# A change to a kernel

A Trainium2 kernel in raw Bass. Each change is traced through the code before it is run; then its result is given, and at the end why.

## The inputs

From the reference program:

~~~python
kernel_name = 'mk_flamingo_gated_d1_seqx_r2_c4f081'
~~~

The reference program's inputs, by name, type and shape:

~~~text
x: float32 [8, 100, 1024]
ctx_512: float32 [8, 722, 256]
g_xattn: float32 [1]
g_ffn: float32 [1]
L0_xattn_Wq: float32 [1024, 1024]
L0_xattn_Wkv_expand: float32 [2048, 256]
L0_xattn_Wout: float32 [1024, 1024]
L0_ffn_w1: float32 [4096, 1024]
L0_ffn_w2: float32 [1024, 4096]
~~~

## The kernel

This version passes the check below. Parts that the changes do not touch are left out, as marked.

~~~python
from contextlib import ExitStack
import concourse.bass as bass
from concourse import mybir
# ... lines 4 to 10 stand in the diff
P = 128
B, S, H = 8, 100, 1024
L = 256
HD = 64
F = 4096
N = B * S
HALF = N // 2
HB = B // 2
KC = H // P
LC = L // P
FC = F // P
LN_EPS = 1e-5
# ... lines 23 to 54 stand in the diff
        k_T = region_h[:, 2 * N:4 * N].rearrange("p (r t) -> p r t", r=2)
        v_rows = region_h[0:S, 4 * N:4 * N + 2 * B * P].rearrange("p (r b f) -> p r b f", r=2, b=B)
        xc_rows = region_h[0:S, 0:HB * H].rearrange("p (b f) -> p b f", b=HB)
        xi_rows = region_h[0:S, HB * H:HB * H + H].bitcast(I16).rearrange("p (r f) -> p r f", r=2)
# ... lines 59 to 61 left out
        NSM = 3
# ... lines 63 to 66 left out
        region_c = sb("region_c", [P, LC * N], F32)
        ctx_sb = region_c[:].rearrange("p (c t) -> p c t", c=LC)
# ... lines 69 to 78 left out
        diag = sb("diag", [S, 2, HALF], F32)
        ident = sb("ident", [P, P], F32)
        ident_b = sb("ident_b", [P, P], BF16)
        ones = sb("ones", [P, P], F32)
# ... lines 83 to 88 stand in the diff
        srcp = sb("srcp", [S, 2, HB], F32)
        gates = sb("gates", [P, 2], F32)
# ... lines 91 to 130 stand in the diff
            p, i = divmod(n, NTILE)
            return (0, 12, 22, 34)[p] + i // (PER, PER, PER, 2)[p]
        tiles_of = {}
# ... lines 134 to 136 left out
        LAST_SLOT = slot_of(NT - 1)
# ... lines 138 to 154 left out
                        10: [("root", 1)], 12: [("round", 4)], 13: [("round", 5)], 14: [("xq", 4)],
                        15: [("round", 6)], 16: [("xq", 5)], 17: [("round", 7)], 18: [("xq", 6)], 19: [("xq", 7)],
                        20: [("d", 1)]}
# ... lines 158 to 180 stand in the diff
                    sp.dma_start(stage[:, n % NSTAGE, :], (w1, w2)[p // 2][i]).then_inc(stage_in[n % NSTAGE], 16)
            for half in range(2):
                for o in range(KC):
                    u = KC * half + o
                    sp.wait_ge(y_added, u + 1)
                    sp.dma_start(out_t[o, :, half * HALF:(half + 1) * HALF], y_sb[:, u % 2, :])\
                        .then_inc(y_out[u % 2], 16)
            for r in range(2):
                sp.wait_ge(y_out[r], 16 * KC)
        @block.gpsimd
        def _(pool):
            pool.memset(ident[:], 0.0).then_inc(pool_own, 1)
            pool.memset(ident_b[:], 0.0).then_inc(pool_own, 1)
            pool.memset(mask[:], 0.0).then_inc(pool_own, 1)
            pool.memset(ones[:], 1.0).then_inc(consts_made, 1)
            pool.wait_ge(pool_own, 3)
            for m in (ident, ident_b):
                pool.affine_select(out=m[:], in_=m[:], compare_op=ALU.not_equal, fill=1.0, base=0,
                                   pattern=[[-1, P]], channel_multiplier=1).then_inc(consts_made, 1)
            pool.affine_select(out=mask[:], in_=mask[:], compare_op=ALU.is_ge, fill=NEG, base=0,
                               pattern=[[-1, S]], channel_multiplier=1).then_inc(consts_made, 1)
            def round_tile(n):
# ... lines 203 to 206 left out
                    pool.wait_ge(scale_done, p // 2 + 1)
                if t >= NWI:
# ... lines 209 to 214 stand in the diff
                    pool.wait_ge(max_done, s + 1)
                    nc.gpsimd.tensor_tensor(sm[:, r], sm[:, r], smax[:, s % 2, :].to_broadcast([S, HB, S]),
                                            ALU.subtract).then_inc(shifted, 1)
                tiles = [n for n in tiles_of.get(s, []) if n // NTILE % 2 == 1]
                for n in tiles[0:1]:
                    round_tile(n)
                if s < NGROUP:
# ... lines 222 to 227 stand in the diff
                pool.wait_ge(s_out, half + 1)
                for j in range(FC):
# ... lines 230 to 232 left out
                    nc.gpsimd.tensor_tensor(h, h, s_bc, ALU.mult).then_inc(h_mul, 1)
        @block.scalar
# ... lines 235 to 258 stand in the diff
                w = stage[:, n % NSTAGE, :]
# ... lines 260 to 272 stand in the diff
                    act.wait_ge(p_turned, g + 1)
                    if g >= 2:
                        act.wait_ge(pv_done, g - 1)
                    nc.scalar.copy(pT[:, g % 2, :], bank[5 + g % 2][0:S, 0:HALF]).then_inc(pT_out, 1)
# ... lines 277 to 289 stand in the diff
                        abs_tile(n)
            def centre(n):
                act.wait_ge(mean_done, n + 1)
                if n == 0:
                    act.wait_ge(pv_done, NGROUP)
                if n == HB:
                    act.wait_ge(xi_done, HB)
                for t in range(2):
                    ins = nc.scalar.activation(xc_rows[:, n % HB, t * 512:(t + 1) * 512],
                                               bank[3 + 2 * (n % 2) + t][0:S, :], ACT.Identity,
                                               bias=tiny[:, 7, n:n + 1])
                ins.then_inc(xc_done, 1)
            def ln2_root(half):
                act.wait_ge(ln2_var, half + 1)
                hs = slice(half * HB, (half + 1) * HB)
                root(tiny[:, 1, hs], tiny[:, 0, hs]).then_inc(ln2_sd, 1)
            def round_x(n):
# ... lines 307 to 309 left out
                nc.scalar.activation(xi_rows[:, n % 2, :], xc_rows[:, n % HB, :], ACT.Copy,
                                     scale=tiny[:, 5, n:n + 1]).then_inc(xi_done, 1)
            def copy_xq(n):
                act.wait_ge(xq_turned, n + 1)
                src = bank[7][:, 0:KC * S // 2].bitcast(BF16).rearrange("p (c t) -> p c t", c=KC)
                nc.scalar.copy(xq_T[:, :, n * S:(n + 1) * S], src).then_inc(xq_out, 1)
            def copy_d(half):
                act.wait_ge(d_done, half + 1)
                nc.scalar.copy(d_bc[:, half, :], bank[7][:, 0:HALF]).then_inc(d_out, 1)
            def gelu(half, j):
# ... lines 320 to 323 left out
                elif q == 0:
                    act.wait_ge(o_done, 2 * KC)
                nc.scalar.activation(h_ring[:, q % HSLOTS, :], bank[q % 3][:, 0:HALF], ACT.Gelu).then_inc(h_done, 1)
            def round_h(q):
# ... lines 328 to 332 left out
                nc.scalar.copy(hint[:, q % 2, :], h_ring[:, q % HSLOTS, :]).then_inc(h_int, 1)
            def copy_s(half):
# ... lines 335 to 340 left out
                nc.scalar.copy(e_bc[:, half, :], bank[4][:, 0:HALF]).then_inc(s_out, 1)
# ... lines 342 to 367 left out
        def _(dve):
            count = [0]
            def link(ins):
                count[0] += 1
                ins.then_inc(dve_own, 1)
                dve.wait_ge(dve_own, count[0])
            def masked_(ins):
                ins.then_inc(masked, 1)
                dve.wait_ge(masked, s + 1)
            def inv_root(hs):
                ve, sd, r, t = (tiny[:, i, hs] for i in range(4))
                link(nc.vector.reciprocal(r, sd))
                link(nc.vector.tensor_tensor(t, r, r, ALU.mult))
# ... lines 381 to 407 stand in the diff
                nc.vector.tensor_copy(v_rows[:, c % 2, half * HB:(half + 1) * HB, :],
                                      bank[u % 3][0:S, :].rearrange("p (b f) -> p b f", b=HB)).then_inc(v_out, 1)
            def clip_tile(n):
                p, i = divmod(n, NTILE)
                t = p // 2 * NTILE + i
                dve.wait_ge(w_int, t + 1)
                if t == 0:
                    dve.wait_ge(tr1_done, 2 * KC)
                if t == NTILE:
                    dve.wait_ge(proj_done, UNITS * KC)
                wq = (w1_q, w2_q)[p // 2]
                dst = wq[:, i] if p < 2 else wq[:, i // 4, i % 4 * KC:(i % 4 + 1) * KC]
                nc.vector.tensor_scalar(dst, wint[:, t % NWI, :].rearrange("p (k m) -> p k m", k=KC), 1.0, -1.0,
                                        ALU.min, ALU.max, saturate=False).then_inc(w_quant, 1)
            def sum_columns(w):
                dve.wait_ge(abs_done, NTILE * (w + 1))
                nc.vector.tensor_reduce(wtot[:, w, 0:1], wsum[:, w, :], AX.X, ALU.add).then_inc(sums_done, 1)
            def finish_scale(w):
                dve.wait_ge(tot_done, w + 1)
                link(nc.vector.tensor_scalar(wtot[:, w, 1:2], bank[7][:, 0:1], 1.0 / (F * H), Q_EPS,
                                             ALU.mult, ALU.max))
# ... lines 429 to 443 stand in the diff
                    dve.wait_ge(consts_made, 4)
                if s >= NSM:
                    dve.wait_ge(p_turned, s - NSM + 1)
                masked_(nc.vector.tensor_tensor(sm[:, r], bank[3 + s % 2][0:S, 0:HALF].rearrange("p (b k) -> p b k", b=HB),
                                             mask[:].unsqueeze(1).to_broadcast([S, HB, S]), ALU.add))
# ... lines 449 to 454 stand in the diff
                if s in SUM_SLOT:
                    sum_columns(SUM_SLOT[s])
                dve.wait_ge(exp_done, s + 1)
                link(nc.vector.tensor_reduce(ssum[:, s % 2, :], sm[:, r], AX.X, ALU.add))
                if s >= 2:
                    dve.wait_ge(normed, s - 1)
                nc.vector.reciprocal(srcp[:, s % 2, :], ssum[:, s % 2, :]).then_inc(rcp_done, 1)
            def gated_add(u):
                half, o = divmod(u, KC)
# ... lines 464 to 472 stand in the diff
                for t in range(2):
                    last = nc.vector.bn_stats(bn[:, n, t, :], bank[3 + 2 * (n % 2) + t][0:S, :])
                link(last)
                link(nc.vector.bn_aggr(mv[:, n, :], bn[:, n, :, :]))
                nc.vector.tensor_scalar(tiny[:, 7, n:n + 1], mv[:, n, 0:1], -1.0, None, ALU.mult).then_inc(mean_done, 1)
            def ln2_absmax(n):
                dve.wait_ge(xc_done, n + 1)
                link(nc.vector.tensor_reduce(tiny[:, 4, n:n + 1], xc_rows[:, n % HB, :], AX.X, ALU.max,
                                             apply_absolute_value=True))
            def ln2_var_step(half):
                hs = slice(half * HB, (half + 1) * HB)
                nc.vector.tensor_scalar(tiny[:, 0, hs], mv[:, hs, 1], LN_EPS, None, ALU.add).then_inc(ln2_var, 1)
            def ln2_scales(half):
                hs = slice(half * HB, (half + 1) * HB)
# ... lines 487 to 492 left out
                nc.vector.scalar_tensor_tensor(k, t, Q_MAX, r, ALU.mult, ALU.mult).then_inc(k_done, 1)
# ... lines 494 to 497 left out
            def spread(r, v):
                return nc.vector.tensor_tensor(diag[:, r, :].rearrange("p (b k) -> p b k", b=HB),
                                               ident[0:S, 0:S].unsqueeze(1).to_broadcast([S, HB, S]),
                                               v.to_broadcast([S, HB, S]), ALU.mult)
            def cast_x(n):
                dve.wait_ge(xi_done, n + 1)
# ... lines 504 to 517 stand in the diff
                    ln2_stats(o - 1)
                if 2 <= o <= 5:
# ... lines 520 to 525 left out
                    cast_x(1)
                if o == 6:
# ... lines 528 to 534 stand in the diff
                dve.wait_ge(f1_done, q + 1)
                if q % FC == 0:
                    dve.wait_ge(d_out, q // FC + 1)
                nc.vector.tensor_tensor(bank[q % 3][:, 0:HALF], bank[q % 3][:, 0:HALF], d_bc[:, q // FC, :], ALU.mult)\
                    .then_inc(f1_scaled, 1)
            def run_max(g):
# ... lines 541 to 543 left out
                if g % (FC // HG) == 0:
                    if g:
                        dve.wait_ge(run_turned, 1)
                    nc.vector.tensor_reduce(run, h, AX.X, ALU.max, apply_absolute_value=True).then_inc(run_done, 1)
# ... lines 548 to 551 left out
            def cast_h(q):
                dve.wait_ge(h_int, q + 1)
                half, j = divmod(q, FC)
                if q == 0:
                    dve.wait_ge(xq_turned, B)
# ... lines 557 to 588 left out
            for u in range(2 * KC):
# ... lines 590 to 601 left out
                dve.wait_ge(y_scaled, u + 1)
                nc.vector.tensor_tensor(y, y, x2_T[:, o, half * HALF:(half + 1) * HALF], ALU.add).then_inc(y_added, 1)
# ... lines 604 to 650 stand in the diff
                for b in range(HB):
                    t = slice((half * HB + b) * S, (half * HB + b + 1) * S)
                    last = nc.tensor.matmul(bank[3 + g % 2][0:S, b * S:(b + 1) * S], q_T[rows, c % 2, t],
                                            k_T[rows, c % 2, t], start=True, stop=True)
                last.then_inc(scores_done, 1)
            def turn_p(g):
# ... lines 657 to 659 left out
                for b in range(HB):
                    last = nc.tensor.transpose(bank[5 + g % 2][0:S, b * S:(b + 1) * S], sm[:, g % NSM, b, :],
                                               ident[0:S, 0:S])
                last.then_inc(p_turned, 1)
            def weigh_v(g):
                c, half, h = g // 4, g // 2 % 2, g % 2
# ... lines 666 to 672 stand in the diff
                    last = nc.tensor.matmul(bank[7][HD * h:HD * (h + 1), b * S:(b + 1) * S],
                                            v_rows[:, c % 2, half * HB + b, HD * h:HD * (h + 1)],
# ... lines 675 to 698 stand in the diff
                    pe.wait_ge((masked, pT_out)[n], NGROUP)
                else:
                    pe.wait_ge(xc_done, n - 1)
                for c in range(KC):
                    last = nc.tensor.transpose(bank[3 + 2 * (n % 2) + c // 4][0:S, c % 4 * P:(c % 4 + 1) * P],
                                               x2_T[:, c, n * S:(n + 1) * S], ident[:])
                last.then_inc(x2_turned, 1)
            def turn_xq(n):
# ... lines 707 to 714 left out
                for c in range(KC):
                    last = nc.tensor.transpose(out[:, c * S:(c + 1) * S], xb_rows[:, n % 2, c * P:(c + 1) * P],
                                               ident_b[0:S, 0:S])
                last.then_inc(xq_turned, 1)
# ... lines 719 to 723 left out
            def hidden(q):
                half, j = divmod(q, FC)
                if q < 3:
                    pe.wait_ge(x2_out, 2 * KC)
# ... lines 728 to 733 left out
                for k in range(KC):
                    last = nc.tensor.matmul(bank[q % 3][:, 0:HALF], w1_q[:, j, k, :],
                                            xq_T[:, k, half * HALF:(half + 1) * HALF],
                                            start=(k == 0), stop=(k == KC - 1))
                last.then_inc(f1_done, 1)
            def turn_run(half):
                pe.wait_ge(run_done, FC // HG * (half + 1))
                for b in range(HB):
                    last = nc.tensor.transpose(bank[3][0:S, b * P:(b + 1) * P], run[:, b * S:(b + 1) * S], ident[:])
                last.then_inc(run_turned, 1)
# ... lines 744 to 748 left out
            def output(u):
# ... lines 750 to 759 left out
                for k in range(FC):
                    last = nc.tensor.matmul(bank[q % 3][:, 0:HALF], w2_q[:, o, k, :], hq[half][:, k, :],
                                            start=(k == 0), stop=(k == FC - 1))
# ... lines 763 to 786 stand in the diff
                    turn_x2(o)
                if o in (6, 7):
# ... lines 789 to 803 left out
def kernel(x, ctx_512, g_xattn, g_ffn, L0_xattn_Wq, L0_xattn_Wkv_expand, L0_xattn_Wout, L0_ffn_w1, L0_ffn_w2):
# ... lines 805 to 807 left out
    def a(v):
        return np.asarray(v)
    x, ctxs = a(x), a(ctx_512)
    def tiles(w):
        o, i = w.shape
        return w.reshape(o // P, P, i // P, P).transpose(0, 3, 2, 1)
    wkv = a(L0_xattn_Wkv_expand)
    arrays = {
# ... lines 816 to 823 stand in the diff
        "g_ffn": np.broadcast_to(a(g_ffn).reshape(1, 1), (P, 1)),
    }
    arrays["w1"] = arrays["w1"].reshape(FC, P, H)
# ... lines 827 to 830 left out
    out = nc.dram_tensor("out_t", (KC, P, N), F32, kind="ExternalOutput").ap()
# ... lines 832 to 835 left out
~~~

## The check

Each version is built for the chip and then run in the instruction-level simulator with its race detector on. The run must end, and the outputs must be finite and agree with the reference within bounds. A version can fail by a data race, a semaphore race, a deadlock, NaN or inf, wrong values, a read of memory that it has not written, or a refusal by the build. The simulator fills memory that was never written with NaN and refuses most reads of bytes that still belong to an earlier tile.

## Change 1, to the kernel above

~~~diff
--- before.py
+++ after.py
@@ -4,7 +4,9 @@
 F32 = mybir.dt.float32
 BF16 = mybir.dt.bfloat16
 F8 = mybir.dt.float8e4
+F16 = mybir.dt.float16
 I16 = mybir.dt.int16
+I32 = mybir.dt.int32
 ALU = mybir.AluOpType
 ACT = mybir.ActivationFunctionType
 AX = mybir.AxisListType
@@ -23,32 +25,40 @@
 Q_EPS = 1e-5
 Q_MAX = 127.0
 NEG = -3.0e38
+TINY = 1e-30
+EXPONENT = 0x7F800000
+TOP = 2.0 ** 14
+XN_SCALE = 2.0 ** 10
 NSTAGE = 4
 NTILE = FC
 NWI = 3
+NJOB = 2 * KC
 HG = 4
 HSLOTS = FC + HG
 NGROUP = 4 * KC
-def flamingo_layer(nc, x_tok, x_t, ctx_t, wqkv, wout, w1, w2, g_attn, g_ffn, out_t):
+def flamingo_layer(nc, x_tok, x_t, ctx_t, wq, wkv, wv, wout, w1, w2, g_attn, g_ffn, out_t):
     with ExitStack() as ctx:
         def sb(name, shape, dt):
             return ctx.enter_context(nc.sbuf_tensor(name, shape, dt))
         def sem(name):
             return ctx.enter_context(nc.semaphore(name))
         region_x = sb("region_x", [P, KC * N], F32)
-        xn_T = region_x[:].rearrange("p (c t) -> p c t", c=KC)
-        x2_T = xn_T
+        xn_T = region_x[:].bitcast(F16).rearrange("p (s c t) -> p s c t", s=2, c=KC)
+        x2_T = region_x[:].rearrange("p (c t) -> p c t", c=KC)
         region_aw = sb("region_aw", [P, max(KC * N + KC * H, HSLOTS * HALF)], F32)
-        attn_T = region_aw[:, 0:KC * N].rearrange("p (c t) -> p c t", c=KC)
-        wout_sb = region_aw[:, KC * N:KC * N + KC * H].rearrange("p (o k m) -> p o k m", o=KC, k=KC)
+        attn_T = region_aw[:, 0:KC * N].bitcast(F16).rearrange("p (s c t) -> p s c t", s=2, c=KC)
+        wout_p = region_aw[:, KC * N:KC * N + KC * H].bitcast(F16).rearrange("p (s o f) -> p s o f", s=2, o=KC)
+        wv_all = region_aw[:, 0:LC * H]
         h_ring = region_aw[:, 0:HSLOTS * HALF].rearrange("p (s t) -> p s t", s=HSLOTS)
         region_w1 = sb("region_w1", [P, B * H], F32)
         x_rows = region_w1[0:S, :].rearrange("p (b f) -> p b f", b=B)
         w1_q = region_w1[:].bitcast(F8).rearrange("p (j k m) -> p j k m", j=FC, k=KC)
         hq_b = region_w1[:, 0:FC * HALF // 2].bitcast(BF16).rearrange("p (j t) -> p j t", j=FC)
         region_w2 = sb("region_w2", [P, B * H], F32)
-        QKV_COLS = (KC + 2 * LC) * P
-        wqkv_sb = region_w2[:, 0:2 * QKV_COLS].rearrange("p (r k m) -> p r k m", r=2, m=P)
+        wq_raw = region_w2[:, 0:2 * H].rearrange("p (r f) -> p r f", r=2)
+        wkv_sb = region_w2[:, 2 * H:3 * H].rearrange("p (r k m) -> p r k m", r=2, m=P)
+        wq_p = region_w2[:, 3 * H:5 * H].bitcast(F16).rearrange("p (r s f) -> p r s f", r=2, s=2)
+        wout_raw = region_w2[:, 5 * H:8 * H].rearrange("p (r f) -> p r f", r=3)
         w2_q = region_w2[:].bitcast(F8).rearrange("p (o k m) -> p o k m", o=KC, k=FC)
         region_h = sb("region_h", [P, FC * HALF // 2], F32)
         q_T = region_h[:, 0:2 * N].rearrange("p (r t) -> p r t", r=2)
@@ -83,6 +93,8 @@
         mask = sb("mask", [S, S], F32)
         bn = sb("bn", [S, B, 2, 6], F32)
         mv = sb("mv", [S, B, 2], F32)
+        sums = sb("sums", [S, 2, B], F32)
+        scratch = region_aw[0:S, LC * H:LC * H + H]
         tiny = sb("tiny", [S, 8, B], F32)
         smax = sb("smax", [S, 2, HB], F32)
         ssum = sb("ssum", [S, 2, HB], F32)
@@ -91,40 +103,52 @@
         gt = sb("gt", [P, 2], F32)
         wsum = sb("wsum", [P, 2, NTILE], F32)
         wtot = sb("wtot", [P, 2, 4], F32)
+        wm = sb("wm", [P, NJOB + 2], F32)
+        wg = sb("wg", [P, NJOB + 2], F32)
+        ws = sb("ws", [P, NJOB + 1], F32)
+        wi = sb("wi", [P, NJOB + 1], F32)
         bank = [ctx.enter_context(nc.psum_tensor(f"bank{i}", [P, 512], F32)) for i in range(8)]
         x_in = [sem(f"x_in{b}") for b in range(B)]
-        ctx_in, g_in, wout_in, xT_in = (sem(n) for n in ("ctx_in", "g_in", "wout_in", "xT_in"))
+        ctx_in, g_in, xT_in = (sem(n) for n in ("ctx_in", "g_in", "xT_in"))
         y_out = [sem(f"y_out{r}") for r in range(2)]
-        wqkv_in = [sem(f"wqkv_in{r}") for r in range(2)]
+        wq_in = [sem(f"wq_in{r}") for r in range(2)]
+        wkv_in = [sem(f"wkv_in{r}") for r in range(2)]
+        wout_in = [sem(f"wout_in{r}") for r in range(3)]
+        wm_done, wg_done, ws_done, w_hi, w_lo, attn_lo, xn_hi, xn_lo, ln1_act, wv_in, v_wm, v_wg, v_ws, act_own = (
+            sem(n) for n in ("wm_done", "wg_done", "ws_done", "w_hi", "w_lo", "attn_lo", "xn_hi", "xn_lo",
+                             "ln1_act", "wv_in", "v_wm", "v_wg", "v_ws", "act_own"))
         stage_in = [sem(f"stage_in{r}") for r in range(NSTAGE)]
-        (consts_made, dve_own, act_own, pool_own, ln1_var, ln1_sd, x_normed, tr1_done, xn_act, xn_dve,
+        (consts_made, dve_own, pool_own, ln1_var, ln1_sd, x_normed, tr1_done,
          proj_done, qk_out, v_out, scores_done, masked, max_done, shifted, exp_done, rcp_done, normed,
          p_turned, pT_out, pv_done, attn_out, abs_done, sums_done, tot_done, scale_done, w_int, w_quant,
          o_done, x2_out, x2_turned, mean_done, xc_done, ln2_var, ln2_sd, k_done, xi_done, xb_done, xq_turned,
          xq_out, d_diag, d_done, d_out, f1_done, f1_scaled, h_done, run_done, run_turned, se_diag, se_done,
          s_out, h_mul, h_int, hq_done, f2_done, y_scaled, y_added, gate_done) = (sem(n) for n in (
-            "consts_made", "dve_own", "act_own", "pool_own", "ln1_var", "ln1_sd", "x_normed", "tr1_done",
-            "xn_act", "xn_dve", "proj_done", "qk_out", "v_out", "scores_done", "masked", "max_done", "shifted",
+            "consts_made", "dve_own", "pool_own", "ln1_var", "ln1_sd", "x_normed", "tr1_done",
+            "proj_done", "qk_out", "v_out", "scores_done", "masked", "max_done", "shifted",
             "exp_done", "rcp_done", "normed", "p_turned", "pT_out", "pv_done", "attn_out", "abs_done",
             "sums_done", "tot_done", "scale_done", "w_int", "w_quant", "o_done", "x2_out", "x2_turned",
             "mean_done", "xc_done", "ln2_var", "ln2_sd", "k_done", "xi_done", "xb_done", "xq_turned", "xq_out",
             "d_diag", "d_done", "d_out", "f1_done", "f1_scaled", "h_done", "run_done", "run_turned", "se_diag",
             "se_done", "s_out", "h_mul", "h_int", "hq_done", "f2_done", "y_scaled", "y_added", "gate_done"))
         UNITS = 6
-        SLOT_UNITS = [(0,), (1,), (2, 3), (4, 5)]
+        SLOT_UNITS = [(0, 1), (2, 3), (4,), (5,)]
         def proj_bank_free(e, u):
             if u < 3:
-                if u == 0:
-                    e.wait_ge(xn_act, KC)
-                    e.wait_ge(xn_dve, KC)
                 return
             c, i = divmod(u - 3, UNITS)
-            if c >= KC:
-                e.wait_ge(x2_out, u - 3 - KC * UNITS + 1)
-            elif i < 4:
-                e.wait_ge(qk_out, 4 * c + i + 1)
+            if i in (2, 3):
+                e.wait_ge(v_out, 2 * c + i - 1)
             else:
-                e.wait_ge(v_out, 2 * c + i - 3)
+                e.wait_ge(qk_out, 4 * c + (i if i < 2 else i - 2) + 1)
+        job_slot = {4 * (c - 2): c for c in range(2, KC)} | {9 + 2 * o: KC + o for o in range(KC)}
+        ORDER = [0, 1] + [job_slot[t] for t in sorted(job_slot)]
+        AT = {job: n for n, job in enumerate(ORDER)}
+        def job_data(job):
+            if job < KC:
+                return wq_raw[:, job % 2], wq_p[:, job % 2], wq_in[job % 2], 16 * (job // 2 + 1)
+            o = job - KC
+            return wout_raw[:, o % 3], wout_p[:, :, o], wout_in[o % 3], 16 * (o // 3 + 1)
         NT = 4 * NTILE
         PER = 3
         def slot_of(n):
@@ -158,23 +182,40 @@
         block = ctx.enter_context(nc.Block())
         @block.sync
         def _(sp):
-            for b in range(HB):
+            def load_wq(c):
+                if c >= 2:
+                    sp.wait_ge(w_lo, AT[c - 2] + 1)
+                sp.dma_start(wq_raw[:, c % 2], wq[c]).then_inc(wq_in[c % 2], 16)
+            def load_wkv(c):
+                if c >= 2:
+                    sp.wait_ge(proj_done, UNITS * (c - 2) + 4)
+                sp.dma_start(wkv_sb[:, c % 2], wkv[c]).then_inc(wkv_in[c % 2], 16)
+            def load_wout(o):
+                if o >= 3:
+                    sp.wait_ge(w_lo, AT[KC + o - 3] + 1)
+                sp.dma_start(wout_raw[:, o % 3], wout[o]).then_inc(wout_in[o % 3], 16)
+            load_wkv(0)
+            sp.dma_start(ctx_sb[:], ctx_t).then_inc(ctx_in, 16)
+            for b in range(2):
                 sp.dma_start(x_rows[:, b, :], x_tok[b]).then_inc(x_in[b], 16)
-            sp.dma_start(ctx_sb[:], ctx_t).then_inc(ctx_in, 16)
-            sp.dma_start(wqkv_sb[:, 0], wqkv[0]).then_inc(wqkv_in[0], 16)
-            for b in range(HB, B):
+            load_wq(0)
+            for b in range(2, B):
                 sp.dma_start(x_rows[:, b, :], x_tok[b]).then_inc(x_in[b], 16)
-            sp.dma_start(wqkv_sb[:, 1], wqkv[1]).then_inc(wqkv_in[1], 16)
+            load_wq(1)
+            load_wkv(1)
+            sp.dma_start(wv_all, wv).then_inc(wv_in, 16)
             sp.dma_start(gates[:, 0:1], g_attn).then_inc(g_in, 16)
             sp.dma_start(gates[:, 1:2], g_ffn).then_inc(g_in, 16)
+            load_wq(2)
+            load_wq(3)
             for s in range(LAST_SLOT + 1):
-                if s % 4 == 0 and 2 <= s // 4 + 1 < KC:
-                    c = s // 4 + 1
-                    sp.wait_ge(proj_done, UNITS * (c - 1))
-                    sp.dma_start(wqkv_sb[:, c % 2], wqkv[c]).then_inc(wqkv_in[c % 2], 16)
-                if 12 <= s < 12 + KC:
-                    o = s - 12
-                    sp.dma_start(wout_sb[:, o], wout[o]).then_inc(wout_in, 16)
+                c, i = s // 4 + 2, s % 4
+                if i == 2 and c < KC:
+                    load_wkv(c)
+                if i == 3 and c + 2 < KC:
+                    load_wq(c + 2)
+                if s >= 6 and s % 2 == 0 and (s - 6) // 2 < KC:
+                    load_wout((s - 6) // 2)
                 for n in tiles_of.get(s, []):
                     p, i = divmod(n, NTILE)
                     stage_free(sp, n)
@@ -209,6 +250,16 @@
                     pool.wait_ge(w_quant, t - NWI + 1)
                 nc.gpsimd.tensor_scalar(wint[:, t % NWI, :], stage[:, n % NSTAGE, :], wtot[:, p // 2, 2:3], 0.0,
                                         ALU.mult, ALU.add).then_inc(w_int, 1)
+            def spread_max(job):
+                n = AT[job]
+                pool.wait_ge(wm_done, n + 1)
+                nc.gpsimd.partition_all_reduce(wg[:, job:job + 1], wm[:, job:job + 1], P,
+                                               bass.bass_isa.ReduceOp.max).then_inc(wg_done, 1)
+            spread_max(0)
+            spread_max(1)
+            pool.wait_ge(v_wm, 1)
+            nc.gpsimd.partition_all_reduce(wg[:, NJOB:NJOB + 2], wm[:, NJOB:NJOB + 2], P,
+                                           bass.bass_isa.ReduceOp.max).then_inc(v_wg, 1)
             for s in range(LAST_SLOT + 1):
                 if s < NGROUP:
                     r = s % NSM
@@ -222,6 +273,8 @@
                     pool.wait_ge(rcp_done, s + 1)
                     nc.gpsimd.tensor_tensor(sm[:, r], sm[:, r], srcp[:, s % 2, :].to_broadcast([S, HB, S]),
                                             ALU.mult).then_inc(normed, 1)
+                if s in job_slot:
+                    spread_max(job_slot[s])
                 for n in tiles[1:]:
                     round_tile(n)
             for half in range(2):
@@ -235,24 +288,44 @@
         def _(act):
             def root(dst, src):
                 return nc.scalar.activation(dst, src, ACT.Sqrt)
-            for half in range(2):
+            def ln1_sums(b):
+                act.wait_ge(x_in[b], 16)
+                if b > 1:
+                    act.wait_ge(ln1_act, b // 2)
+                nc.scalar.activation(scratch, x_rows[:, b, :], ACT.Copy, accum_out=sums[:, 0, b:b + 1])\
+                    .then_inc(act_own, 1)
+                act.wait_ge(act_own, b // 2 * 2 + 1)
+                nc.scalar.mul(tiny[:, 7, b:b + 1], sums[:, 0, b:b + 1], -1.0 / H).then_inc(act_own, 1)
+                act.wait_ge(act_own, b // 2 * 2 + 2)
+                nc.scalar.activation(scratch, x_rows[:, b, :], ACT.Square, bias=tiny[:, 7, b:b + 1],
+                                     accum_out=sums[:, 1, b:b + 1]).then_inc(ln1_act, 1)
+            def ln1_root(half):
                 act.wait_ge(ln1_var, half + 1)
                 root(tiny[:, 1, half * HB:(half + 1) * HB], tiny[:, 0, half * HB:(half + 1) * HB]).then_inc(ln1_sd, 1)
-            for half in range(2):
-                for c in range(0, KC, 2):
-                    act.wait_ge(tr1_done, half * KC + c + 1)
-                    nc.scalar.copy(xn_T[:, c, half * HALF:(half + 1) * HALF], bank[c][:, 0:HALF]).then_inc(xn_act, 1)
-            act.wait_ge(g_in, 32)
-            nc.scalar.activation(gt[:], gates[:], ACT.Tanh).then_inc(gate_done, 1)
+            def copy_xn(m):
+                half, c = divmod(m, KC)
+                act.wait_ge(tr1_done, m + 1)
+                nc.scalar.copy(xn_T[:, 0, c, half * HALF:(half + 1) * HALF], bank[3 + m % 5][:, 0:HALF])\
+                    .then_inc(xn_hi, 1)
+            def split_hi(job):
+                raw, pair, _, _ = job_data(job)
+                act.wait_ge(ws_done, AT[job] + 1)
+                if 2 <= job < KC:
+                    act.wait_ge(proj_done, UNITS * (job - 1))
+                nc.scalar.activation(pair[:, 0], raw, ACT.Copy, scale=ws[:, job:job + 1]).then_inc(w_hi, 1)
             def copy_unit(c, i):
                 u = UNITS * c + i
                 half = i % 2
                 act.wait_ge(proj_done, u + 1)
-                dst = (q_T, k_T)[i // 2]
                 if c >= 2:
                     act.wait_ge(scores_done, 4 * (c - 1))
-                nc.scalar.mul(dst[:, c % 2, half * HALF:(half + 1) * HALF], bank[u % 3][:, 0:HALF],
-                              (HD ** -0.5, 1.0)[i // 2]).then_inc(qk_out, 1)
+                t = slice(half * HALF, (half + 1) * HALF)
+                if i < 2:
+                    ins = nc.scalar.copy(k_T[:, c % 2, t], bank[u % 3][:, 0:HALF])
+                else:
+                    ins = nc.scalar.activation(q_T[:, c % 2, t], bank[u % 3][:, 0:HALF], ACT.Copy,
+                                               scale=wi[:, c:c + 1])
+                ins.then_inc(qk_out, 1)
             def abs_tile(n):
                 p, i = divmod(n, NTILE)
                 stage_wait(act, n)
@@ -260,13 +333,29 @@
                 if p // 2 * NTILE + i > 0:
                     act.wait_ge(abs_done, p // 2 * NTILE + i)
                 nc.scalar.activation(w, w, ACT.Abs, accum_out=wsum[:, p // 2, i:i + 1]).then_inc(abs_done, 1)
-            for i in range(4):
-                copy_unit(0, i)
+            ln1_sums(1)
+            copy_unit(0, 0)
+            copy_unit(0, 1)
+            ln1_sums(3)
+            ln1_root(0)
+            split_hi(0)
+            ln1_sums(5)
+            for m in range(KC):
+                copy_xn(m)
+            ln1_sums(7)
+            copy_unit(0, 4)
+            ln1_root(1)
+            for m in range(KC, 2 * KC):
+                copy_xn(m)
+            split_hi(1)
+            copy_unit(0, 5)
+            act.wait_ge(g_in, 32)
+            nc.scalar.activation(gt[:], gates[:], ACT.Tanh).then_inc(gate_done, 1)
             for s in range(LAST_SLOT + 1):
                 c = s // 4 + 1
                 if c < KC:
                     for i in SLOT_UNITS[s % 4]:
-                        if i < 4:
+                        if i not in (2, 3):
                             copy_unit(c, i)
                 if 1 <= s <= NGROUP:
                     g = s - 1
@@ -277,13 +366,17 @@
                 if 3 <= s <= NGROUP + 1 and s % 2 == 1:
                     q = (s - 3) // 2
                     act.wait_ge(pv_done, 2 * q + 2)
-                    nc.scalar.copy(attn_T[:, q // 2, (q % 2) * HALF:(q % 2 + 1) * HALF], bank[7][:, 0:HALF])\
-                        .then_inc(attn_out, 1)
+                    if q == 0:
+                        act.wait_ge(v_ws, 1)
+                    nc.scalar.activation(attn_T[:, 0, q // 2, (q % 2) * HALF:(q % 2 + 1) * HALF], bank[7][:, 0:HALF],
+                                         ACT.Copy, scale=ws[:, NJOB:NJOB + 1]).then_inc(attn_out, 1)
                 if s < NGROUP:
                     act.wait_ge(shifted, s + 1)
                     nc.scalar.activation(sm[:, s % NSM], sm[:, s % NSM], ACT.Exp).then_inc(exp_done, 1)
-                if s == 26:
-                    act.wait_ge(proj_done, UNITS * (KC - 1) + 2)
+                if s - 1 in job_slot:
+                    split_hi(job_slot[s - 1])
+                if s == 28:
+                    act.wait_ge(proj_done, UNITS * KC)
                     act.dma_start(x2_T, x_t).then_inc(xT_in, 16)
                 for n in tiles_of.get(s, []):
                     if n // NTILE % 2 == 0:
@@ -381,27 +474,76 @@
                 link(nc.vector.tensor_tensor(t, t, ve, ALU.mult))
                 link(nc.vector.tensor_scalar(t, t, -0.5, 1.5, ALU.mult, ALU.add))
                 link(nc.vector.tensor_tensor(r, r, t, ALU.mult))
-            for half in range(2):
+            def largest(job):
+                raw, _, arrived, value = job_data(job)
+                dve.wait_ge(arrived, value)
+                nc.vector.tensor_reduce(wm[:, job:job + 1], raw, AX.X, ALU.max, apply_absolute_value=True)\
+                    .then_inc(wm_done, 1)
+            def power_below(v):
+                link(nc.vector.tensor_scalar(v, v, TINY, None, ALU.max))
+                link(nc.vector.tensor_scalar(v.bitcast(I32), v.bitcast(I32), EXPONENT, None, ALU.bitwise_and))
+            def scale(job):
+                dve.wait_ge(wg_done, AT[job] + 1)
+                g = wg[:, job:job + 1]
+                power_below(g)
+                link(nc.vector.reciprocal(ws[:, job:job + 1], g))
+                if job < KC:
+                    nc.vector.tensor_scalar(wi[:, job:job + 1], g, HD ** -0.5 / (TOP * XN_SCALE), None, ALU.mult)
+                else:
+                    if job == KC:
+                        dve.wait_ge(gate_done, 1)
+                    link(nc.vector.tensor_scalar(wi[:, job:job + 1], g, 1.0 / TOP, wi[:, NJOB:NJOB + 1],
+                                                 ALU.mult, ALU.mult))
+                    nc.vector.tensor_tensor(wi[:, job:job + 1], wi[:, job:job + 1], gt[:, 0:1], ALU.mult)
+                nc.vector.tensor_scalar(ws[:, job:job + 1], ws[:, job:job + 1], TOP, None, ALU.mult).then_inc(ws_done, 1)
+            def split_lo(job):
+                raw, pair, _, _ = job_data(job)
+                dve.wait_ge(w_hi, AT[job] + 1)
+                nc.vector.scalar_tensor_tensor(pair[:, 1], raw, ws[:, job:job + 1], pair[:, 0],
+                                               ALU.mult, ALU.subtract).then_inc(w_lo, 1)
+            def v_magnitudes():
+                dve.wait_ge(ctx_in, 16)
+                dve.wait_ge(wv_in, 16)
+                nc.vector.tensor_reduce(wm[:, NJOB:NJOB + 1], region_c[:], AX.X, ALU.max, apply_absolute_value=True)
+                nc.vector.tensor_reduce(wm[:, NJOB + 1:NJOB + 2], wv_all, AX.X, ALU.max, apply_absolute_value=True)\
+                    .then_inc(v_wm, 1)
+            def attn_scale():
+                dve.wait_ge(v_wg, 1)
+                g = wg[:, NJOB:NJOB + 1]
+                link(nc.vector.scalar_tensor_tensor(g, g, float(L), wg[:, NJOB + 1:NJOB + 2], ALU.mult, ALU.mult))
+                power_below(g)
+                link(nc.vector.reciprocal(ws[:, NJOB:NJOB + 1], g))
+                nc.vector.tensor_scalar(wi[:, NJOB:NJOB + 1], g, 1.0 / TOP, None, ALU.mult)
+                nc.vector.tensor_scalar(ws[:, NJOB:NJOB + 1], ws[:, NJOB:NJOB + 1], TOP, None, ALU.mult)\
+                    .then_inc(v_ws, 1)
+            def ln1_stats(b):
+                dve.wait_ge(x_in[b], 16)
+                for t in range(2):
+                    last = nc.vector.bn_stats(bn[:, b, t, :], x_rows[:, b, t * 512:(t + 1) * 512])
+                link(last)
+                link(nc.vector.bn_aggr(mv[:, b, :], bn[:, b, :, :]))
+            def ln1_norm(half):
                 hs = slice(half * HB, (half + 1) * HB)
-                for b in range(half * HB, (half + 1) * HB):
-                    dve.wait_ge(x_in[b], 16)
-                    for t in range(2):
-                        last = nc.vector.bn_stats(bn[:, b, t, :], x_rows[:, b, t * 512:(t + 1) * 512])
-                    link(last)
-                    link(nc.vector.bn_aggr(mv[:, b, :], bn[:, b, :, :]))
-                nc.vector.tensor_scalar(tiny[:, 0, hs], mv[:, hs, 1], LN_EPS, None, ALU.add).then_inc(ln1_var, 1)
+                even, odd = (slice(half * HB + i, (half + 1) * HB, 2) for i in range(2))
+                nc.vector.tensor_scalar(tiny[:, 7, even], mv[:, even, 0], -1.0, None, ALU.mult)
+                nc.vector.tensor_scalar(tiny[:, 0, even], mv[:, even, 1], LN_EPS, None, ALU.add)
+                dve.wait_ge(ln1_act, HB // 2 * (half + 1))
+                nc.vector.tensor_scalar(tiny[:, 0, odd], sums[:, 1, odd], 1.0 / H, LN_EPS, ALU.mult, ALU.add)\
+                    .then_inc(ln1_var, 1)
                 dve.wait_ge(ln1_sd, half + 1)
                 inv_root(hs)
+                link(nc.vector.tensor_scalar(tiny[:, 2, hs], tiny[:, 2, hs], XN_SCALE, None, ALU.mult))
                 for b in range(half * HB, (half + 1) * HB):
-                    nc.vector.tensor_scalar(x_rows[:, b, :], x_rows[:, b, :], mv[:, b, 0:1], tiny[:, 2, b:b + 1],
-                                            ALU.subtract, ALU.mult).then_inc(x_normed, 1)
-            for half in range(2):
-                for c in range(1, KC, 2):
-                    dve.wait_ge(tr1_done, half * KC + c + 1)
-                    nc.vector.tensor_copy(xn_T[:, c, half * HALF:(half + 1) * HALF], bank[c][:, 0:HALF])\
-                        .then_inc(xn_dve, 1)
+                    nc.vector.tensor_scalar(x_rows[:, b, :], x_rows[:, b, :], tiny[:, 7, b:b + 1], tiny[:, 2, b:b + 1],
+                                            ALU.add, ALU.mult).then_inc(x_normed, 1)
+            def xn_low(m):
+                half, c = divmod(m, KC)
+                t = slice(half * HALF, (half + 1) * HALF)
+                dve.wait_ge(xn_hi, m + 1)
+                nc.vector.tensor_tensor(xn_T[:, 1, c, t], bank[3 + m % 5][:, 0:HALF], xn_T[:, 0, c, t], ALU.subtract)\
+                    .then_inc(xn_lo, 1)
             def copy_v(c, half):
-                u = UNITS * c + 4 + half
+                u = UNITS * c + 2 + half
                 dve.wait_ge(proj_done, u + 1)
                 if c >= 2:
                     dve.wait_ge(pv_done, 4 * (c - 1))
@@ -429,15 +571,40 @@
                 link(nc.vector.reciprocal(wtot[:, w, 2:3], wtot[:, w, 1:2]))
                 nc.vector.tensor_scalar(wtot[:, w, 3:4], wtot[:, w, 1:2], 1.0 / Q_MAX, None, ALU.mult)\
                     .then_inc(scale_done, 1)
-            for half in range(2):
-                copy_v(0, half)
+            ln1_stats(0)
+            largest(0)
+            ln1_stats(2)
+            ln1_norm(0)
+            scale(0)
+            copy_v(0, 0)
+            copy_v(0, 1)
+            ln1_stats(4)
+            split_lo(0)
+            for m in range(KC):
+                xn_low(m)
+            ln1_stats(6)
+            ln1_norm(1)
+            largest(1)
+            for m in range(KC, 2 * KC):
+                xn_low(m)
+            scale(1)
+            v_magnitudes()
+            split_lo(1)
+            attn_scale()
+            def attn_low(q):
+                dve.wait_ge(attn_out, q + 1)
+                c, t = q // 2, slice(q % 2 * HALF, (q % 2 + 1) * HALF)
+                nc.vector.scalar_tensor_tensor(attn_T[:, 1, c, t], bank[7][:, 0:HALF], ws[:, NJOB:NJOB + 1],
+                                               attn_T[:, 0, c, t], ALU.mult, ALU.subtract).then_inc(attn_lo, 1)
             for s in range(NGROUP):
                 c = s // 4 + 1
+                if s % 4 == 1 and c < KC:
+                    for half in range(2):
+                        copy_v(c, half)
+                if s >= 4 and s % 2 == 0:
+                    attn_low((s - 4) // 2)
                 if SUM_SLOT.get(s - 1) is not None:
                     finish_scale(SUM_SLOT[s - 1])
-                if s % 4 == 3 and c < KC:
-                    for half in range(2):
-                        copy_v(c, half)
                 r = s % NSM
                 dve.wait_ge(scores_done, s + 1)
                 if s == 0:
@@ -449,6 +616,12 @@
                 if s >= 2:
                     dve.wait_ge(shifted, s - 1)
                 nc.vector.tensor_reduce(smax[:, s % 2, :], sm[:, r], AX.X, ALU.max).then_inc(max_done, 1)
+                if s in job_slot:
+                    largest(job_slot[s])
+                if s - 1 in job_slot:
+                    scale(job_slot[s - 1])
+                if s - 2 in job_slot:
+                    split_lo(job_slot[s - 2])
                 for n in tiles_of.get(s - 1, []):
                     if n // NTILE % 2 == 1:
                         clip_tile(n)
@@ -464,9 +637,9 @@
                 dve.wait_ge(o_done, u + 1)
                 if u == 0:
                     dve.wait_ge(xT_in, 16)
-                    dve.wait_ge(gate_done, 1)
                 x2 = x2_T[:, o, half * HALF:(half + 1) * HALF]
-                nc.vector.scalar_tensor_tensor(x2, bank[u % 3][:, 0:HALF], gt[:, 0:1], x2, ALU.mult, ALU.add)\
+                nc.vector.scalar_tensor_tensor(x2, bank[u % 3][:, 0:HALF], wi[:, KC + o:KC + o + 1], x2,
+                                               ALU.mult, ALU.add)\
                     .then_inc(x2_out, 1)
             def ln2_stats(n):
                 dve.wait_ge(x2_turned, n + 1)
@@ -504,14 +677,17 @@
                 if n >= 2:
                     dve.wait_ge(xq_turned, n - 1)
                 nc.vector.tensor_copy(xb_rows[:, n % 2, :], xi_rows[:, n % 2, :]).then_inc(xb_done, 1)
+            attn_low(2 * KC - 2)
             for u in range(2 * KC):
+                if u == 3:
+                    attn_low(2 * KC - 1)
                 gated_add(u)
-                if u == 0:
+                if u == 3:
                     sum_columns(1)
-                if u == 1:
+                if u == 4:
                     finish_scale(1)
-                if u >= 2:
-                    for n in tiles_of[34 + u - 2]:
+                if u >= 5:
+                    for n in tiles_of[34 + u - 5]:
                         clip_tile(n)
                 o = u - KC
                 if 1 <= o <= 4:
@@ -528,7 +704,7 @@
                     cast_x(2)
                 if o == 7:
                     cast_x(3)
-            for s in (48, 49):
+            for s in range(45, LAST_SLOT + 1):
                 for n in tiles_of[s]:
                     clip_tile(n)
             def scale_block(q):
@@ -604,47 +780,56 @@
         @block.tensor
         def _(pe):
             pe.wait_ge(consts_made, 4)
-            for half in range(2):
+            def turn_x(half):
                 pe.wait_ge(x_normed, HB * (half + 1))
                 for c in range(KC):
-                    if half:
-                        pe.wait_ge((xn_act, xn_dve)[c % 2], c // 2 + 1)
+                    m = half * KC + c
+                    if m >= 5:
+                        pe.wait_ge(xn_lo, m - 4)
                     for b in range(HB):
-                        last = nc.tensor.transpose(bank[c][:, b * S:(b + 1) * S],
+                        last = nc.tensor.transpose(bank[3 + m % 5][:, b * S:(b + 1) * S],
                                                    x_rows[:, half * HB + b, c * P:(c + 1) * P], ident[0:S, 0:S])
                     last.then_inc(tr1_done, 1)
-            def half_of(v, half):
-                return v[..., half * HALF:(half + 1) * HALF]
+            def split_product(out, w, x, ks, first, final):
+                for k in ks:
+                    wk = [w[:, p, k * P:(k + 1) * P] for p in range(2)]
+                    xk = [x[:, p, k] for p in range(2)]
+                    for n, (a, b) in enumerate(((0, 0), (0, 1), (1, 0))):
+                        last = nc.tensor.matmul(out, wk[a], xk[b], start=(k == first and n == 0),
+                                                stop=(k == final and n == 2))
+                return last
             def project(c, i):
                 u = UNITS * c + i
                 half = i % 2
                 proj_bank_free(pe, u)
+                w = wkv_sb[:, c % 2]
+                t = slice(half * HALF, (half + 1) * HALF)
                 if i == 0:
-                    pe.wait_ge(wqkv_in[c % 2], 16 * (c // 2 + 1))
-                if u == 2:
-                    pe.wait_ge(ctx_in, 16)
-                w = wqkv_sb[:, c % 2]
+                    pe.wait_ge(wkv_in[c % 2], 16 * (c // 2 + 1))
+                    if c == 0:
+                        pe.wait_ge(ctx_in, 16)
                 if i < 2:
-                    for k in range(KC):
-                        last = nc.tensor.matmul(bank[u % 3][:, 0:HALF], w[:, k, :],
-                                                xn_T[:, k, half * HALF:(half + 1) * HALF],
-                                                start=(k == 0), stop=(k == KC - 1))
+                    for k in range(LC):
+                        last = nc.tensor.matmul(bank[u % 3][:, 0:HALF], w[:, k, :], ctx_sb[:, k, t],
+                                                start=(k == 0), stop=(k == LC - 1))
                 elif i < 4:
-                    for k in range(LC):
-                        last = nc.tensor.matmul(bank[u % 3][:, 0:HALF], w[:, KC + k, :],
-                                                ctx_sb[:, k, half * HALF:(half + 1) * HALF],
-                                                start=(k == 0), stop=(k == LC - 1))
-                else:
                     for b in range(HB):
                         n = half * HB + b
                         for k in range(LC):
                             last = nc.tensor.matmul(bank[u % 3][0:S, b * P:(b + 1) * P],
-                                                    ctx_sb[:, k, n * S:(n + 1) * S], w[:, KC + LC + k, :],
+                                                    ctx_sb[:, k, n * S:(n + 1) * S], w[:, LC + k, :],
                                                     start=(k == 0), stop=(k == LC - 1))
+                else:
+                    pe.wait_ge(w_lo, AT[c] + 1)
+                    if c == 0:
+                        pe.wait_ge(xn_lo, KC * (half + 1))
+                    last = split_product(bank[u % 3][:, 0:HALF], wq_p[:, c % 2], xn_T[:, :, :, t], range(KC), 0, KC - 1)
                 last.then_inc(proj_done, 1)
             def scores(g):
                 c, half, h = g // 4, g // 2 % 2, g % 2
                 pe.wait_ge(qk_out, 4 * c + 3 + half)
+                if g == 0:
+                    pe.wait_ge(xn_lo, 2 * KC)
                 if g >= 2:
                     pe.wait_ge(masked, g - 1)
                 rows = slice(HD * h, HD * (h + 1))
@@ -666,7 +851,7 @@
                 pe.wait_ge(pT_out, g + 1)
                 pe.wait_ge(v_out, 2 * c + half + 1)
                 if h == 0 and g:
-                    pe.wait_ge(attn_out, g // 2)
+                    pe.wait_ge(attn_lo, g // 2)
                 if g - 10 in (0,):
                     pe.wait_ge(scale_done, 1)
                 for b in range(HB):
@@ -675,24 +860,23 @@
                                             pT[:, g % 2, b * S:(b + 1) * S], start=True, stop=True)
                 last.then_inc(pv_done, 1)
             def total(w, groups):
-                pe.wait_ge(attn_out, groups)
+                pe.wait_ge(attn_lo, groups)
                 pe.wait_ge(sums_done, w + 1)
                 nc.tensor.matmul(bank[7][:, 0:1], ones[:], wtot[:, w, 0:1], start=True, stop=True).then_inc(tot_done, 1)
-            def out_proj(u):
+            def out_proj(u, ks=range(KC)):
                 half, o = divmod(u, KC)
-                pe.wait_ge(attn_out, 2 * KC - 1 + half)
-                if u == 0:
-                    pe.wait_ge(wout_in, 16 * KC)
-                if u < 3:
-                    pe.wait_ge(v_out, 2 * KC)
-                    pe.wait_ge(qk_out, 4 * KC)
-                else:
-                    pe.wait_ge(x2_out, u - 2)
-                for k in range(KC):
-                    last = nc.tensor.matmul(bank[u % 3][:, 0:HALF], wout_sb[:, o, k, :],
-                                            attn_T[:, k, half * HALF:(half + 1) * HALF],
-                                            start=(k == 0), stop=(k == KC - 1))
-                last.then_inc(o_done, 1)
+                if 0 in ks:
+                    pe.wait_ge(w_lo, NJOB)
+                    if u < 3:
+                        pe.wait_ge(v_out, 2 * KC)
+                        pe.wait_ge(qk_out, 4 * KC)
+                    else:
+                        pe.wait_ge(x2_out, u - 2)
+                pe.wait_ge(attn_lo, 2 * ks[-1] + 1 + half)
+                last = split_product(bank[u % 3][:, 0:HALF], wout_p[:, :, o],
+                                     attn_T[:, :, :, half * HALF:(half + 1) * HALF], ks, 0, KC - 1)
+                if KC - 1 in ks:
+                    last.then_inc(o_done, 1)
             def turn_x2(n):
                 pe.wait_ge(x2_out, KC * (n // HB + 1))
                 if n < 2:
@@ -763,24 +947,35 @@
                     if u == 1 and k == KC:
                         spread_se(1)
                 last.then_inc(f2_done, 1)
-            for i in range(UNITS):
+            for i in range(4):
                 project(0, i)
+            turn_x(0)
+            project(0, 4)
+            turn_x(1)
+            project(0, 5)
             for s in range(NGROUP + 2):
                 c = s // 4 + 1
                 if c < KC:
                     for i in SLOT_UNITS[s % 4]:
                         project(c, i)
+                if 28 <= s < 31:
+                    out_proj(s - 28, range(KC - 1))
                 if s < NGROUP:
                     scores(s)
-                else:
-                    out_proj(s - NGROUP)
+                if s == NGROUP:
+                    out_proj(0, range(KC - 1, KC))
                 if 1 <= s <= NGROUP:
                     turn_p(s - 1)
+                if s == NGROUP:
+                    out_proj(1, range(KC - 1, KC))
+                    out_proj(2, range(KC - 1, KC))
                 if s >= 2:
                     weigh_v(s - 2)
+                if s == NGROUP:
+                    out_proj(3)
                 if s in SUM_SLOT:
                     total(SUM_SLOT[s], (s - 1) // 2)
-            for u in range(2, 2 * KC):
+            for u in range(4, 2 * KC):
                 out_proj(u)
                 o = u - KC
                 if 0 <= o < HB:
@@ -816,8 +1011,10 @@
         "x_tok": x,
         "x_t": x.reshape(N, KC, P).transpose(2, 1, 0),
         "ctx_t": ctxs[:, :S].reshape(N, LC, P).transpose(2, 1, 0),
-        "wqkv": np.concatenate([tiles(a(L0_xattn_Wq)), tiles(wkv[:H]), tiles(wkv[H:])], axis=2),
-        "wout": tiles(a(L0_xattn_Wout)),
+        "wq": tiles(a(L0_xattn_Wq)).reshape(KC, P, H),
+        "wkv": np.concatenate([tiles(wkv[:H]), tiles(wkv[H:])], axis=2),
+        "wv": tiles(wkv[H:]).transpose(1, 0, 2, 3).reshape(P, LC * H),
+        "wout": tiles(a(L0_xattn_Wout)).reshape(KC, P, H),
         "w1": tiles(a(L0_ffn_w1)),
         "w2": tiles(a(L0_ffn_w2)).reshape(KC, P, 4, KC * P).transpose(0, 2, 1, 3),
         "g_attn": np.broadcast_to(a(g_xattn).reshape(1, 1), (P, 1)),
~~~

### Trace

1. Hunks in order.
 - dtypes F16 and I32 and constants are added; `flamingo_layer` takes `wq, wkv, wv`.
 - `region_x`, `region_aw` and `region_w2` get fp16 pair views, plus `wv_all` and `scratch`.
 - Small tiles `sums, wm, wg, ws, wi` and new semaphores; `SLOT_UNITS` becomes k, v, q order; `proj_bank_free` is rewritten; `job_slot`/`AT` are added.
 - SP: new loaders. Pool: `spread_max`.
 - ACT: `ln1_sums`, `copy_xn`, `split_hi`, scaled q and attention copies.
 - DVE: `largest`, `scale`, `split_lo`, `xn_low`, `attn_low`; the tail moves three trips later.
 - PE: `turn_x` on banks 3 to 7, `split_product`, early `out_proj` pieces.
 - Host: arrays reshaped.

2. View sizes. `xn_T` has 2*8*800 fp16 = 6400 words, all of `region_x`. `attn_T` fills words 0..6399 of `region_aw`, `wout_p` 6400..14591. `region_w2`: 0..2H `wq_raw`, 2H..3H `wkv_sb` (2*4*128 = 1024), 3H..5H `wq_p` (4096 fp16 = 2048 words), 5H..8H `wout_raw`. Nothing overlaps. Host `wkv` is (8,128,4,128) and `wv` is 2048 wide, both fitting. New SBUF is a few hundred bytes per partition.

3. Is `wv_all` (words 0..2047) or `scratch` (2048..3071) overwritten early by `attn_T`? The high half spans 0..3199 and is written by ACT; its first write has `act.wait_ge(v_ws, 1)`, after DVE's read of `wv_all`. The low half begins at 3200, beyond `scratch`. ACT alone wrote `scratch`, and `ln1_root(1)` waits for `ln1_var`, which follows DVE's wait `ln1_act >= 4`. Closed.

4. LN1 sums. For b=1 the waits on `act_own` are 1 and 2; b=3 gives 3 and 4; b=7 gives 7 and 8. `ln1_act` reaches 2 after b=3 and 4 after b=7, as `HB // 2 * (half + 1)` asks. ACT writes odd columns of `tiny[:, 7]`, DVE even ones. Square with bias -mean, divided by H, is the variance. Each row is normalised in place only after ACT's reads of that half. Uses of `act_own` in left-out lines cannot be inspected.

5. Prelude cycle? PE's `project(0,0..3)` needs only `wkv_in` and `ctx_in`; bank reuse at u=3 needs `qk_out >= 1`, given by ACT's `copy_unit(0,0)` before `ln1_sums(3)`. DVE runs `ln1_norm(0)`, whose `ln1_sd` comes from ACT's `ln1_root(0)`; `scale(0)` needs Pool's `wg_done >= 1`; `split_hi(0)` follows. `project(0,4)` needs `xn_lo >= 8` and `w_lo >= 1`, both from DVE before `ln1_norm(1)`. ACT's `ln1_root(1)` stands after `copy_unit(0,4)`, which needs `proj_done >= 5`, and PE reaches that before `turn_x(1)`. Then `scale(1)`, `split_lo(1)`, and Pool's `v_wm` proceed. The chain ends.

6. Banks in `turn_x`: m=5 reuses bank 3 and waits `xn_lo >= 1`; m=8 uses bank 6 and waits 4; m=15 uses bank 3 and waits 11. `xn_low` waits for `xn_hi`, so ACT and DVE never read one bank together. The skill's PSUM page says concurrent access by bank and quadrant errs even for two reads; the semaphores separate them. `scores(0)` waits `xn_lo >= 16` before reusing banks 3 to 6.

7. Projection banks. For u-3 with i=0,1 the wait is `qk_out` 4c+1, 4c+2; for i=4,5, 4c+3, 4c+4; for i=2,3, `v_out` 2c+1, 2c+2. ACT copies 0,1,4,5 in that order, so the counts agree. `project(7,5)` at s=27 waits on unit (7,2), `v_out >= 15`, made by DVE at slot 25.

8. Jobs. `ORDER` is 0,1,2,3,4,8,9,5,10,11,6,12,13,7,14,15. Slot s: DVE `largest`, Pool `spread_max`; slot s+1: DVE `scale`, ACT `split_hi`; s+2: `split_lo`. For job 2, `split_hi` at slot 1 waits `proj_done >= 6`, so the old pair is spent. For job 7 (slot 20), `split_hi` at 21 waits 36, reached at PE slot 19, and `project(7,4)` at 26 has `w_lo` 14 from slot 22. Job 15: low part at 25, before the `w_lo >= 16` wait at 28.

9. Do SP's waits block needed loads? `load_wout(3)` at s=12 waits `w_lo >= 6`, DVE slot 11. `load_wq(4)` at s=3 waits 3, DVE slot 2. `load_wkv(2)` at s=2 waits `proj_done >= 4`. All refer to earlier slots. Each buffer's next DMA follows the reader's wait on the prior count, so one semaphore never counts two loads in flight.

10. Attention bank 7. PE slot 12, g=10, waits `attn_lo >= 5`; DVE slot 12 begins with `attn_low(4)`, needing `attn_out` 5 from ACT slot 11, needing `pv_done` 10 from PE slot 11. `copy_v` at slots 1 mod 4 waits `pv_done` 4(c-1) = s-1, given by `weigh_v(s-2)`, which has odd g and no `attn_lo` wait. `SUM_SLOT` is left out; the g=10 wait points to slot 11 for the first total, where `attn_lo >= 5` comes before `finish_scale(0)` in DVE slot 12.

11. Early output. PE slot 28 waits `attn_lo >= 13`: `attn_low(12)` is first in DVE slot 28, needing only PE slot 27. Banks 0 to 2 stay open until slot 32 with `start` only at k=0, and no projection follows slot 27. At 32 the last k waits 15, given by `attn_low(14)` after the DVE loop. DVE then does `gated_add(0..2)`, `attn_low(15)`, `gated_add(3)`; `out_proj(3)` needs `x2_out >= 1` and is issued in slot 32. If the second total is at slot 33, its `attn_lo >= 16` and `sums_done >= 2` are met without `out_proj(4)`. `finish_scale(1)` follows at u=4, before clips of tiles 34 on; slots 45..49 finish the list.

12. `x_t` overwriting `xn_T`: ACT waits `proj_done >= 48`, all q products. `w2_q` writes come after `proj_done` 48 and all `split_lo`. `h_ring` waits `o_done`, 16.

13. Values. `power_below` leaves g with g <= max < 2g, so scaled weights stay below 32768, inside fp16. `wi` holds g*HD^-0.5/(TOP*XN_SCALE) for q and g*p*gate/TOP^2 for the output, the exact inverses. The three fp16 products drop only low times low. The attention bound L*max*max keeps the high part finite. The vector page states that bit-vector immediates pass as raw bits, which fits the I32 mask; all operands are SBUF or PSUM on engines allowed them, and Pool sees only SBUF.

14. Forecast: no printed line leaves an access unordered. The riskiest new access is the second read of bank 7 by `attn_low`, closed by `pe.wait_ge(attn_lo, g // 2)` and DVE's wait on `attn_out`. Remaining doubt is in unseen lines and the builder's treatment of `partition_all_reduce`.

Verdict before the run: it passes the check (chance of passing: 80 in 100).

### Result

The version passed the check.

## Why change 1 passed

A near version deadlocked:

~~~text
DeadlockException: Deadlock detected!
simulate(): machine quiescent with 5 timeline(s) still parked — deadlock:
  Core 0: DVE waits for PL, PL waits for DVE.
  Core 0: DVE is stuck at I-2736 (EventSemaphore, just before kernel.py:562): w_int (Sem163) is 32 and must be >= 33. PL I-666 (TensorScalarPtr, kernel.py:251) would add 1, but comes 1 instruction after I-665, where PL is stuck; 31 more instructions would add to it.
  Core 0: PL is stuck at I-665 (EventSemaphore, just before kernel.py:251): scale_done (Sem162) is 1 and must be >= 2. DVE I-2757 (TensorScalarPtr, kernel.py:572) would add 1, but comes 11 instructions after I-2736, where DVE is stuck.
[cut]
~~~

From that version to this one:

~~~diff
--- before.py
+++ after.py
@@ -687,6 +687,6 @@
                 if u == 4:
                     finish_scale(1)
-                if u >= 2:
-                    for n in tiles_of[34 + u - 2]:
+                if u >= 5:
+                    for n in tiles_of[34 + u - 5]:
                         clip_tile(n)
                 o = u - KC
@@ -705,5 +705,5 @@
                 if o == 7:
                     cast_x(3)
-            for s in (48, 49):
+            for s in range(45, LAST_SLOT + 1):
                 for n in tiles_of[s]:
                     clip_tile(n)
~~~

DVE runs in order, so the first clip of a w2 tile must stand after `finish_scale(1)`. For that tile, p = 3 and i = 0, so t = 32. `clip_tile` waits `w_int` for 33, and Pool's rounding before it waits `scale_done` for `p // 2 + 1` = 2. Only `finish_scale(1)` gives that 2.

This version calls `sum_columns(1)` at u = 3 and `finish_scale(1)` at u = 4. `if u >= 5:` takes `tiles_of[34]` at u = 5, so the scale is ready before any clip needs it.

The near version had `if u >= 2:`, which put `tiles_of[34]` at u = 2. The message shows DVE parked at `w_int` 32 of 33, Pool parked at `scale_done` 1 of 2, and the instruction that would raise it, I-2757, 11 instructions behind DVE's own wait. DVE waits for Pool and Pool for DVE.

If the second total is in slot 33, `finish_scale(1)` cannot come at u = 2 without moving the rest: that total then waits `attn_lo` for 16, and `attn_low(2 * KC - 1)`, which gives the 16th, stands at u = 3. The slot sits in left-out lines; `sum_columns(1)` itself waits only on `abs_done`. The deciding rule is the code's semaphore order, confirmed by the message.

On a chip. No chip run of this version is shown, and a pass in the simulator leaves that open.

The trace in hindsight. The forecast was right. Step 11 decided it: it set `finish_scale(1)` at u = 4 before the clips, though without following `scale_done` to `w_int`. Its words "before clips of tiles 34 on" are false: 34 is the slot, and `slot_of` puts tiles 96 and 97 there. The other recounted numbers hold, among them the `ORDER` list, `v_out` 15 at slot 27 and slots 45 to 49 for the tail. The slots of the totals in steps 10 and 11 rested on left-out `SUM_SLOT` lines. Step 9's words "one semaphore never counts two loads in flight" hold for the reused weight buffers but not for `g_in`, which counts both gate loads; ACT's wait for the full 32 makes that harmless. The pass settles, for the checker, the doubts of step 14 about unseen lines and `partition_all_reduce`.

To carry over. When a change delays a scale on one in-order engine, check that every later-stage wait on that engine whose producer on another engine needs that scale still stands after the instruction that makes it.
